# A change to a kernel

A Trainium2 kernel in Tile for eight cores. Each change is traced through the code before it is run; then its result is given, and at the end why.

## The inputs

From the reference program:

~~~python
kernel_name = 'mk_xattn_ffn_d1_seqx_r4_475a6a'
~~~

The reference program's inputs, by name, type and shape, before any split over the cores:

~~~text
x: bfloat16 [2, 512, 512]
ctx_2048: bfloat16 [2, 1024, 512]
L0_xattn_q_w: bfloat16 [512, 512]
L0_xattn_q_b: bfloat16 [512]
L0_xattn_k_w: bfloat16 [512, 512]
L0_xattn_k_b: bfloat16 [512]
L0_xattn_v_w: bfloat16 [512, 512]
L0_xattn_v_b: bfloat16 [512]
L0_xattn_k_img_w: bfloat16 [512, 512]
L0_xattn_k_img_b: bfloat16 [512]
L0_xattn_v_img_w: bfloat16 [512, 512]
L0_xattn_v_img_b: bfloat16 [512]
L0_xattn_o_w: bfloat16 [512, 512]
L0_xattn_o_b: bfloat16 [512]
L0_xattn_norm_q_w: bfloat16 [512]
L0_xattn_norm_k_w: bfloat16 [512]
L0_xattn_norm_k_img_w: bfloat16 [512]
L0_ffn_in_gamma: bfloat16 [512]
L0_ffn_in_beta: bfloat16 [512]
L0_ffn_agg_w: bfloat16 [512, 512]
L0_ffn_agg_b: bfloat16 [512]
L0_ffn_pn_gamma: bfloat16 [512]
L0_ffn_pn_beta: bfloat16 [512]
L0_ffn_d1_w: bfloat16 [512, 2048]
L0_ffn_d1_b: bfloat16 [2048]
L0_ffn_d2_w: bfloat16 [2048, 512]
L0_ffn_d2_b: bfloat16 [512]
L0_ffn_bc_w: bfloat16 [512, 512]
L0_ffn_bc_b: bfloat16 [512]
L0_ffn_gate_w: bfloat16 [512, 512]
L0_ffn_gate_b: bfloat16 [512]
L0_ffn_out_gamma: bfloat16 [512]
L0_ffn_out_beta: bfloat16 [512]
~~~

## The kernel

This version passes the check below.

~~~python
import math
import concourse.bass as bass
from concourse import mybir
from concourse.masks import make_identity
BF = mybir.dt.bfloat16
F32 = mybir.dt.float32
AF = mybir.ActivationFunctionType
ALU = mybir.AluOpType
AX = mybir.AxisListType
A8 = ("core_a", "core_b", "hbm")
A4 = ("core_b", "hbm")
def input_shard_spec():
    s = {"ctx_2048": ("core_a", None, None)}
    for n in ("q", "k", "v", "k_img", "v_img"):
        s[f"L0_xattn_{n}_w"] = (A4, None)
        s[f"L0_xattn_{n}_b"] = (A4,)
    for n in ("q", "k", "k_img"):
        s[f"L0_xattn_norm_{n}_w"] = (A4,)
    s["L0_ffn_d1_w"] = (None, A8)
    s["L0_ffn_d1_b"] = (A8,)
    s["L0_ffn_d2_w"] = (A8, None)
    return s
ERF_P = [-2.72614225801306e-10, 2.77068142495902e-08, -2.10102402082508e-06, -5.69250639462346e-05,
         -7.34990630326855e-04, -2.95459980854025e-03, -1.60960333262415e-02]
ERF_Q = [0.0, 0.0, -1.45660718464996e-05, -2.13374055278905e-04, -1.68282697438203e-03, -7.37332916720468e-03,
         -1.42647390514189e-02]
def kernel(tc, ins, outs):
    nc = tc.nc
    V, S, G, T = nc.vector, nc.scalar, nc.gpsimd, nc.tensor
    out = outs[0]
    X = lambda n: ins["L0_xattn_" + n]
    Fn = lambda n: ins["L0_ffn_" + n]
    with tc.sbuf_pool(name="sb", bufs=1) as sb, tc.psum_pool(name="psc", bufs=2) as psc, \
            tc.psum_pool(name="poz", bufs=1) as poz, tc.psum_pool(name="pm", bufs=2) as pm, tc.manual_schedule():
        _n = [0]
        def tl(shape, dt=F32, name=None):
            _n[0] += 1
            return sb.tile(shape, dt, name=(name or "t") + str(_n[0]))
        r_ss = tl([128, 8, 12], F32, "r_ss")
        r_al = tl([128, 8, 1], BF, "r_al")
        rst9 = [tl([128, 9, 8], F32, "rst9") for _ in range(4)]
        r_at = tl([128, 8, 64], BF, "r_at")
        r_fin = tl([128, 8, 512], BF, "r_fin")
        shared = [r_ss, r_al, r_at, r_fin]
        pm_i = [0]
        def bank(dt=F32):
            return pm.tile([128, 512 if dt == F32 else 1024], dt, name="m")
        with tc.collective(replica_groups=[list(range(8))], shared_outs=[t[:] for t in shared] + [t[:, 0:8, :] for t in rst9], sems=8) as cc:
            sems = list(cc.sems)
            ctx = tl([128, 8, 512], BF, "ctx")
            csrc = ins["ctx_2048"][0].rearrange("(t p) c -> p t c", p=128)
            wn = {}
            for n in ("k_img", "k", "q", "v_img", "v"):
                wn[n] = tl([128, 512], BF, "w" + n)
            vec = tl([45, 128], BF, "vec")
            row = lambda ap: ap.rearrange("(r f) -> r f", f=128)
            chunked = lambda ap: ap.rearrange("(t p) c -> p t c", p=128)
            one = lambda ap: ap.rearrange("(o f) -> o f", o=1)
            D = nc.sync.dma_start
            ident = tl([128, 128], BF, "ident")
            make_identity(nc, ident[:])
            vecK = tl([5, 128], BF, "vecK")
            vecA = tl([2, 128], BF, "vecA")
            xs = tl([128, 4, 512], BF, "xs")
            qb = tl([128, 128], BF, "qb")
            V.memset(qb[:], 0.0)
            bS = nc.sync.partition_id()
            xsrc = ins["x"][bass.ds(bS // 4, 1)].rearrange("o (t p) c -> p (o t) c", p=128)
            S.dma_start(out=wn["k_img"][:], in_=X("k_img_w")[:, :])
            S.dma_start(out=ctx[:, 0:2], in_=csrc[:, 0:2])
            D(out=xs[:, 0:2], in_=xsrc[:, 0:2])
            S.dma_start(out=wn["k"][:], in_=X("k_w")[:, :])
            D(out=xs[:, 2:4], in_=xsrc[:, 2:4])
            S.dma_start(out=ctx[:, 2:4], in_=csrc[:, 2:4])
            S.preload_act_table_set("natural_log_exp_and_others")
            G.dma_start(out=vecA[0:1, :], in_=row(X("k_b")[:]))
            G.dma_start(out=vecA[1:2, :], in_=row(X("k_img_b")[:]))
            D(out=ctx[:, 4:6], in_=csrc[:, 4:6])
            D(out=ctx[:, 6:8], in_=csrc[:, 6:8])
            D(out=wn["q"][:], in_=X("q_w")[:, :])
            D(out=wn["v_img"][:], in_=X("v_img_w")[:, :])
            D(out=wn["v"][:], in_=X("v_w")[:, :])
            G.dma_start(out=qb[0:1, :], in_=one(X("q_b")[:]))
            for r, ap in enumerate((X("norm_q_w"), X("norm_k_w"), X("norm_k_img_w"), X("v_b"), X("v_img_b"))):
                G.dma_start(out=vecK[r:r + 1, :], in_=row(ap[:]))
            own = tl([128, 4, 512], BF, "own")
            D(out=own[:], in_=chunked(X("o_w")[:, :]))
            for r, ap in ((0, Fn("d1_b")), (2, Fn("in_gamma")), (6, Fn("in_beta")), (10, Fn("agg_b")), (14, Fn("pn_gamma")),
                          (18, Fn("pn_beta")), (22, Fn("d2_b")), (26, X("o_b"))):
                k = ap.shape[0] // 128
                D(out=vec[r:r + k, :], in_=row(ap[:]))
            for b in range(2):
                D(out=vec[30 + 4 * b:34 + 4 * b, :], in_=ins["x"][b, 511, :].rearrange("(c f) -> c f", f=128))
            aggw = tl([128, 4, 512], BF, "aggw")
            D(out=aggw[:], in_=chunked(Fn("agg_w")[:, :]))
            d1 = tl([128, 4, 256], BF, "d1")
            D(out=d1[:], in_=chunked(Fn("d1_w")[:, :]))
            d2 = tl([128, 2, 512], BF, "d2")
            D(out=d2[:], in_=chunked(Fn("d2_w")[:, :]))
            rows = tl([1, 3, 512], BF, "rows")
            for i, ap in enumerate((X("o_b"), Fn("bc_b"), Fn("gate_b"))):
                D(out=rows[:, i], in_=one(ap[:]))
            bcw = tl([128, 4, 512], BF, "bcw")
            D(out=bcw[:], in_=chunked(Fn("bc_w")[:, :]))
            gw = tl([128, 4, 512], BF, "gw")
            D(out=gw[:], in_=chunked(Fn("gate_w")[:, :]))
            xres = tl([128, 512], BF, "xres")
            for b in range(2):
                D(out=xres[64 * b:64 * b + 64, :], in_=ins["x"][b, bass.ds(bS * 64, 64), :])
            og = tl([128, 512], BF, "og")
            D(out=og[:], in_=one(Fn("out_gamma")[:]).broadcast_to([128, 512]))
            ob = tl([128, 512], BF, "ob")
            D(out=ob[:], in_=one(Fn("out_beta")[:]).broadcast_to([128, 512]))
            ones = tl([128, 512], BF, "ones")
            V.memset(ones[:], 1.0)
            bV = V.partition_id()
            sq2 = tl([128, 128], F32, "sq2")
            V.memset(sq2[:], math.sqrt(2.0) / 512.0)
            onesm = tl([128, 128], BF, "onesm")
            V.memset(onesm[:], 1.0)
            V.memset(onesm[0:1, :], 0.0)
            ind = tl([128, 4], F32, "ind")
            V.memset(ind[:], 0.0)
            for h in range(4):
                V.memset(ind[32 * h:32 * h + 32, h:h + 1], 1.0)
            eps = tl([128, 2], F32, "eps")
            V.memset(eps[:, 0:1], 1e-6)
            V.memset(eps[:, 1:2], 1e-5)
            mhalf = tl([128, 2], F32, "mhalf")
            V.memset(mhalf[:], -0.5)
            onef = tl([1, 128], F32, "onef")
            V.memset(onef[:], 1.0)
            ep4 = tl([1, 16], F32, "ep4")
            V.memset(ep4[:], 0.0)
            V.memset(ep4[0:1, 2:4], 2e-6)
            sD0 = tl([128, 4, 2, 7], F32, "sD0")
            V.memset(sD0[:], 0.0)
            sC = tl([128, 4, 2, 7], F32, "sC")
            for i, v in enumerate(ERF_P):
                V.memset(sC[:, :, 0, i:i + 1], v)
            for i, v in enumerate(ERF_Q):
                V.memset(sC[:, :, 1, i:i + 1], v)
            sel = tl([2, 128], BF, "sel")
            G.memset(sel[:], 1.0)
            G.affine_select(out=sel[:], in_=sel[:], pattern=[[1, 128]], compare_op=ALU.is_ge, fill=0.0, base=0, channel_multiplier=-64)
            G.affine_select(out=sel[:], in_=sel[:], pattern=[[-1, 128]], compare_op=ALU.is_ge, fill=0.0, base=63, channel_multiplier=64)
            wps = bank()
            for _ in range(6):
                T.matmul(wps[:], ones[:, 0:128], ones[:], start=True, stop=True)
            tb = [0]
            def tbank():
                tb[0] += 1
                k = tb[0] % 4
                if k == 1:
                    return poz.tile([128, 1024], BF, name="O")
                if k == 3:
                    return poz.tile([128, 1024], BF, name="Z")
                return bank(BF)
            cpy = {"v": V.tensor_copy, "s": S.copy}
            wT = {}
            def wtrans(n, e):
                ps = tbank()
                for c in range(4):
                    T.transpose(ps[:, 128 * c:128 * c + 128], wn[n][:, 128 * c:128 * c + 128], ident[:])
                wT[n] = tl([128, 4, 128], BF, "wT" + n)
                cpy[e](wT[n][:].rearrange("p a b -> p (a b)"), ps[:, 0:512])
            ctxT = tl([128, 4, 1024], BF, "ctxT")
            def ctrans(p):
                for half in range(2):
                    ps = tbank()
                    for ci in range(2):
                        for t in range(2):
                            c = 2 * half + ci
                            T.transpose(ps[:, 256 * ci + 128 * t:256 * ci + 128 * t + 128], ctx[:, 2 * p + t, 128 * c:128 * c + 128], ident[:])
                    cpy["vs"[half]](ctxT[:, 2 * half:2 * half + 2, 256 * p:256 * p + 256], ps[:, 0:512].rearrange("p (a b) -> p a b", a=2))
            kT = tl([128, 1024], BF, "kT")
            kq = tl([128, 1024], BF, "kq")
            xn = tl([128, 4, 512], BF, "xn")
            bst = tl([128, 4, 6], F32, "bst")
            mv = tl([128, 4, 2], F32, "mv")
            lnt = tl([128, 4], F32, "lnt")
            rx = tl([128, 4], F32, "rx")
            xT = tl([128, 4, 512], BF, "xT")
            def xstats(t0):
                for t in (t0, t0 + 1):
                    V.bn_stats(bst[:, t], xs[:, t])
                for t in (t0, t0 + 1):
                    V.bn_aggr(mv[:, t], bst[:, t])
            def xnorm(t0):
                S.activation(lnt[:, t0:t0 + 2], mv[:, t0:t0 + 2, 1], AF.Ln, bias=eps[:, 1:2])
                S.activation(rx[:, t0:t0 + 2], lnt[:, t0:t0 + 2], AF.Exp, scale=-0.5)
                for t, e in ((t0, V), (t0 + 1, V)):
                    e.tensor_scalar(xn[:, t], xs[:, t], mv[:, t, 0:1], rx[:, t:t + 1], op0=ALU.subtract, op1=ALU.mult)
            def kevac(pp, lo, hi, o, bi, sq=True):
                n = hi - lo
                V.tensor_scalar(kT[:, lo:hi], pp[:, o:o + n], colA[:, bi:bi + 1], None, op0=ALU.add)
                if sq:
                    S.activation(kq[:, lo:hi], kT[:, lo:hi], AF.Square)
            vv = tl([128, 8, 128], BF, "vv")
            vim = tl([1, 128], BF, "vim")
            psV = []
            def vproj(hf):
                psV.append(psc.tile([128, 512], F32, name="sc"))
                for t in range(4 * hf, 4 * hf + 4):
                    w = "v_img" if t < 2 else "v"
                    for c in range(4):
                        T.matmul(psV[hf][:, 128 * (t % 4):128 * (t % 4) + 128], ctxT[:, c, 128 * t:128 * t + 128], wT[w][:, c], start=c == 0, stop=c == 3)
            def xbn(t):
                V.bn_stats(bst[:, t], xs[:, t])
            def xag(t0):
                for t in (t0, t0 + 1):
                    V.bn_aggr(mv[:, t], bst[:, t])
                S.activation(lnt[:, t0:t0 + 2], mv[:, t0:t0 + 2, 1], AF.Ln, bias=eps[:, 1:2])
                S.activation(rx[:, t0:t0 + 2], lnt[:, t0:t0 + 2], AF.Exp, scale=-0.5)
            def xap(t):
                V.tensor_scalar(xn[:, t], xs[:, t], mv[:, t, 0:1], rx[:, t:t + 1], op0=ALU.subtract, op1=ALU.mult)
            wtrans("k_img", "s")
            xbn(0)
            ctrans(0)
            wtrans("k", "s")
            xbn(1)
            xag(0)
            wp = psc.tile([128, 1024], F32, name="sc")
            for _ in range(5):
                T.matmul(wp[:, 0:256], ones[:, 0:128], ones[:, 0:256], start=True, stop=True)
            psv = tbank()
            T.transpose(psv[:, 0:2], vecA[:], ident[0:2, 0:2])
            colA = tl([128, 2], F32, "colA")
            V.tensor_copy(colA[:], psv[:, 0:2])
            xbn(2)
            ctrans(1)
            xbn(3)
            xag(2)
            ctrans(2)
            psA = psc.tile([128, 1024], F32, name="sc")
            for c in range(4):
                T.matmul(psA[:, 0:257], wT["k_img"][:, c], ctxT[:, c, 0:257], start=c == 0, stop=c == 3)
            kevac(psA, 0, 257, 0, 1, False)
            for c in range(4):
                T.matmul(psA[:, 512:767], wT["k"][:, c], ctxT[:, c, 257:512], start=c == 0, stop=c == 3)
            ctrans(3)
            kevac(psA, 257, 512, 512, 0, False)
            G.tensor_tensor(kq[:, 0:512], kT[:, 0:512], kT[:, 0:512], op=ALU.mult)
            wtrans("q", "s")
            wtrans("v_img", "s")
            xap(0)
            xap(1)
            psB = psc.tile([128, 512], F32, name="sc")
            for c in range(4):
                T.matmul(psB[:], wT["k"][:, c], ctxT[:, c, 512:1024], start=c == 0, stop=c == 3)
            wtrans("v", "s")
            xap(2)
            xap(3)
            V.tensor_scalar(kT[:, 512:1024], psB[:], colA[:, 0:1], None, op0=ALU.add)
            vproj(0)
            S.activation(kq[:, 512:1024], kT[:, 512:1024], AF.Square)
            for c in range(4):
                ps = tbank()
                for t in range(4):
                    T.transpose(ps[:, 128 * t:128 * t + 128], xn[:, t, 128 * c:128 * c + 128], ident[:])
                cpy["vs"[c % 2]](xT[:, c], ps[:, 0:512])
                if c == 1:
                    S.copy(vv[:, 0:4].rearrange("p a b -> p (a b)"), psV[0][:])
            vproj(1)
            psm = bank()
            for c in range(4):
                T.matmul(psm[0:1, 0:128], ctxT[:, c, 256:257], wT["v_img"][:, c], start=c == 0, stop=c == 3)
            V.tensor_copy(vim[:], psm[0:1, 0:128])
            pss = bank()
            for t in range(8):
                T.matmul(pss[:, t:t + 1], kq[:, 128 * t:128 * t + 128], ones[:, 0:1], start=True, stop=True)
            ssl = tl([128, 12], F32, "ssl")
            V.tensor_copy(ssl[:, 0:8], pss[:, 0:8])
            V.tensor_copy(vv[:, 4:8].rearrange("p a b -> p (a b)"), psV[1][:])
            psq = psc.tile([128, 1024], F32, name="sc")
            pq_ = lambda t: psq[:, 512 * (t // 2) + 128 * (t % 2):512 * (t // 2) + 128 * (t % 2) + 128]
            junk = tl([128, 512], BF, "junk")
            for t in range(4):
                o = pq_(t)
                T.matmul(o, ones[:, 0:128], qb[:], start=True, stop=False)
                for c in range(4):
                    T.matmul(o, xT[:, c, 128 * t:128 * t + 128], wT["q"][:, c], start=False, stop=c == 3)
            for t in range(4):
                S.activation(junk[:, 128 * t:128 * t + 128], pq_(t), AF.Square, accum_out=ssl[:, 8 + t:9 + t])
            n1 = cc.remote_dma_broadcast_einops(r_ss[:], ssl[:], remote_sem=sems[0], repeat="R p f -> S p R f")
            psv = bank(BF)
            T.transpose(psv[:, 0:5], vecK[:], ident[0:5, 0:5])
            colK = tl([128, 5], F32, "colK")
            V.tensor_copy(colK[:], psv[:, 0:5])
            V.memset(vv[0:1, 2, :], 0.0)
            wqk = tl([128, 2], F32, "wqk")
            for i in range(2):
                V.scalar_tensor_tensor(out=wqk[:, i:i + 1], in0=colK[:, 0:1], scalar=1.0 / math.sqrt(32.0), in1=colK[:, 1 + i:2 + i],
                                       op0=ALU.mult, op1=ALU.mult)
            indw = tl([128, 2, 4], F32, "indw")
            for i in range(2):
                V.tensor_scalar(indw[:, i], ind[:], wqk[:, i:i + 1], None, op0=ALU.mult)
            qbd = tl([128, 4], BF, "qbd")
            qbi = tl([128, 4], BF, "qbi")
            vb = tl([128, 1], F32, "vb")
            V.tensor_tensor(vb[:], colK[:, 3:4], colK[:, 4:5], op=ALU.add)
            oT = tl([128, 4, 512], BF, "oT")
            for c in range(4):
                ps = tbank()
                for t in range(4):
                    T.transpose(ps[:, 128 * t:128 * t + 128], own[:, t, 128 * c:128 * c + 128], ident[:])
                cpy["vs"[c % 2]](oT[:, c], ps[:, 0:512])
            cc.wait_inc(sems[0], n1, acquire=[r_ss[:]])
            sst = tl([128, 12], F32, "sst")
            V.reduce_sum(sst[:], r_ss[:, bass.ds((bV // 4) * 4, 4), :].rearrange("p r t -> p t r"), axis=AX.X)
            rl = tl([128, 12], F32, "rl")
            rs = tl([128, 12], F32, "rs")
            S.activation(rl[:], sst[:], AF.Ln, scale=1.0 / 512.0, bias=eps[:, 0:1])
            S.activation(rs[:], rl[:], AF.Exp, scale=-0.5)
            qs = tl([128, 4, 128], BF, "qs")
            V.tensor_tensor(qs[:].rearrange("p (a t) d -> p a t d", a=2), psq[:].rearrange("p (a t d) -> p a t d", a=2, d=128)[:, :, 0:2, :],
                            rs[:, 8:12].rearrange("p (a t) -> p a t", a=2).unsqueeze(3).broadcast_to([128, 2, 2, 128]), op=ALU.mult)
            psT = tbank()
            for t in range(4):
                T.transpose(psT[:, 128 * t:128 * t + 128], qs[:, t], ident[:])
            qT = tl([128, 512], BF, "qT")
            V.tensor_copy(qT[:], psT[:, 0:512])
            qm = tl([128, 4, 512], BF, "qm")
            qmi = tl([128, 4, 512], BF, "qmi")
            V.tensor_scalar(qbd[:], indw[:, 0], qT[:, 511:512], None, op0=ALU.mult)
            V.tensor_scalar(qbi[:], indw[:, 1], qT[:, 511:512], None, op0=ALU.mult)
            for h in range(4):
                V.tensor_scalar(qm[:, h], qT[:], indw[:, 0, h:h + 1], None, op0=ALU.mult)
            psO = {}
            aT = {}
            P = {}
            def scores(t, hp):
                ps = psc.tile([128, 1024], F32, name="sc")
                for i in range(2):
                    T.matmul(ps[:, 512 * i:512 * i + 512], kT[:, 128 * t:128 * t + 128], (qmi if t < 2 else qm)[:, 2 * hp + i, :], start=True, stop=True)
                if t == 2:
                    for i in range(2):
                        T.matmul(ps[0:1, 512 * i:512 * i + 512], kT[:, 256:257], qmi[:, 2 * hp + i, :], start=True, stop=True)
                p = tl([128, 1024], BF, "P")
                P[t, hp] = p
                return ps, p
            def expo(t, ps, p):
                S.activation(p[:], ps[:], AF.Exp, scale=rs[:, t:t + 1])
            def av(t, a, first, last, zz):
                if first and zz == 0:
                    psO[a] = (poz.tile([128, 512], F32, name="O"), poz.tile([128, 512], F32, name="Z"))
                d = psO[a][zz]
                for h in range(4):
                    p = P[t, h // 2][:, 512 * (h % 2):512 * (h % 2) + 512]
                    hs = slice(32 * h, 32 * h + 32)
                    if t == 2 and a == 0:
                        l, rr = (ones[0:1, 0:32] if zz else vim[0:1, hs]), p[0:1, :]
                    elif zz:
                        l, rr = (onesm if t == 2 else ones)[:, 0:32], p
                    else:
                        l, rr = vv[:, t, hs], p
                    T.matmul(d[hs, :], l, rr, start=first, stop=last, tile_position=(0, 32 * h), skip_group_check=True)
            def norm(a):
                o, z = psO[a]
                lz = tl([128, 512], F32, "lz")
                S.activation(lz[:], z[:], AF.Ln)
                S.activation(lz[:], lz[:], AF.Exp, scale=-1.0)
                res = tl([128, 512], F32, "aT")
                V.tensor_tensor(res[:], o[:], lz[:], op=ALU.mult)
                aT[a] = res
            bc8 = lambda a: a.unsqueeze(1).broadcast_to([128, 4, 2])
            gcol = lambda i: cols[:, i:i + 4].unsqueeze(2).broadcast_to([128, 4, 2])
            sqt = [tl([128, 4, 2, 2], F32, "sqt") for _ in range(2)]
            cols = tl([128, 45], F32, "cols")
            cs = tl([128, 2], F32, "cs")
            b1 = tl([128, 2], F32, "b1")
            bcs = tl([2, 512], BF, "bcs")
            rsq2 = math.sqrt(0.5)
            def fin_stats(sq, e_mm=True):
                V.scalar_tensor_tensor(out=sq[:, :, 1, :], in0=sq[:, :, 0, :], scalar=math.sqrt(2.0), in1=sq[:, :, 0, :], op0=ALU.mult, op1=ALU.mult)
            def stat_mm(sq):
                ps = bank()
                T.matmul(ps[:, 0:16], onef[:], ep4[:], start=True, stop=False)
                T.matmul(ps[:, 0:16], sq2[:], sq[:].rearrange("p c k b -> p (c k b)"), start=False, stop=True)
                return ps
            def var_of(ps):
                m4 = tl([128, 4], F32, "m4")
                var = tl([128, 2], F32, "var")
                V.reduce_sum(m4[:], ps[:, 0:16].rearrange("p (c k) -> p k c", c=4), axis=AX.X)
                for b in range(2):
                    V.scalar_tensor_tensor(out=var[:, b:b + 1], in0=m4[:, b:b + 1], scalar=m4[:, b:b + 1], in1=m4[:, 2 + b:3 + b],
                                           op0=ALU.mult, op1=ALU.subtract, reverse1=True)
                return m4, var
            def chain():
                psl = bank()
                for t in range(2, 8):
                    T.matmul(psl[:, 4 * t:4 * t + 4], kT[:, 128 * t:128 * t + 128], qbd[:], start=True, stop=True)
                for t in range(2):
                    T.matmul(psl[:, 4 * t:4 * t + 4], kT[:, 128 * t:128 * t + 128], qbi[:], start=True, stop=True)
                T.matmul(psl[0:1, 8:12], kT[:, 256:257], qbi[:], start=True, stop=True)
                sl = tl([128, 8, 4], F32, "sl")
                V.tensor_tensor(sl[:], psl[:, 0:32].rearrange("p (t h) -> p t h", h=4), rs[:, 0:8].unsqueeze(2).broadcast_to([128, 8, 4]), op=ALU.mult)
                pl = tl([128, 8, 4], BF, "pl")
                S.activation(pl[:], sl[:], AF.Exp)
                for h in range(4):
                    V.tensor_scalar(qmi[:, h], qT[:], indw[:, 1, h:h + 1], None, op0=ALU.mult)
                yield 0.0
                psa = bank()
                seqs = {0: [(0, 0), (1, 0), (2, 1)], 1: [(2, 2), (3, 0), (4, 0), (5, 0), (6, 0), (7, 0)]}
                for z in (1, 0):
                    for a in range(2):
                        ts = seqs[a]
                        for i, (t, m) in enumerate(ts):
                            st, sp = i == 0, i == len(ts) - 1
                            o = psa[:, 8 * z + 4 * a:8 * z + 4 * a + 4]
                            if m == 1:
                                T.matmul(o, ones[0:1, 0:128] if z else vim[:], pl[0:1, t, :], start=st, stop=sp)
                            else:
                                T.matmul(o, (onesm[:] if m == 2 else ones[:, 0:128]) if z else vv[:, t, :], pl[:, t, :], start=st, stop=sp)
                rz = tl([128, 2, 4], F32, "rz")
                rzf = rz[:].rearrange("p a h -> p (a h)")
                V.reciprocal(rzf, psa[:, 8:16])
                V.tensor_tensor(rz[:], rz[:], ind[:].unsqueeze(1).broadcast_to([128, 2, 4]), op=ALU.mult)
                V.tensor_tensor(rzf, psa[:, 0:8], rzf, op=ALU.mult)
                al0 = tl([128, 1], F32, "al0")
                V.reduce_sum(al0[:], rzf, axis=AX.X)
                al = tl([128, 1], BF, "al")
                V.tensor_tensor(al[:], al0[:], vb[:], op=ALU.add)
                n2 = cc.remote_dma_broadcast_einops(r_al[:], al[:], remote_sem=sems[1], repeat="R p f -> S p R f")
                yield 0.2
                psv = bank(BF)
                T.transpose(psv[:, 0:38], vec[0:38, :], ident[0:38, 0:38])
                V.tensor_copy(cols[:, 0:38], psv[:, 0:38])
                base = tl([128, 4, 2], F32, "base")
                V.tensor_tensor(base[:], cols[:, 30:38].rearrange("p (b c) -> p c b", c=4), gcol(26), op=ALU.add)
                yield 1.2
                cc.wait_inc(sems[1], n2, acquire=[r_al[:]])
                ps = bank()
                for oc in range(4):
                    for j in range(4):
                        T.matmul(ps[:, 2 * oc:2 * oc + 2], oT[:, j, 128 * oc:128 * oc + 128],
                                 r_al[:].rearrange("p (b j) o -> p j (b o)", j=4)[:, j, :], start=j == 0, stop=j == 3)
                sq = sqt[0]
                V.tensor_tensor(sq[:, :, 0, :], ps[:, 0:8].rearrange("p (c b) -> p c b", b=2), base[:], op=ALU.add)
                fin_stats(sq)
                yield 0.8
                ps = stat_mm(sq)
                m4, var = var_of(ps)
                w = tl([128, 2], F32, "w")
                V.tensor_scalar(w[:], var[:], 0.5 * (1 + 1e-6), 1e-11 - 1e-6 * (1 + 1e-6), op0=ALU.mult, op1=ALU.add)
                V.tensor_scalar(w[:], w[:], 1e-11, None, op0=ALU.max)
                r = tl([128, 2], F32, "r")
                G.tensor_tensor(r[:], w[:], mhalf[:], op=ALU.pow)
                m = tl([128, 2], F32, "m")
                V.tensor_scalar(m[:], m4[:, 0:2], rsq2, None, op0=ALU.mult)
                y = tl([128, 4, 2], F32, "y")
                V.tensor_tensor(y[:], sq[:, :, 0, :], bc8(m[:]), op=ALU.subtract)
                V.tensor_tensor(y[:], y[:], gcol(2), op=ALU.mult)
                yb = tl([128, 4, 2], BF, "yb")
                V.tensor_tensor(y[:], y[:], bc8(r[:]), op=ALU.mult)
                V.tensor_tensor(yb[:], y[:], gcol(6), op=ALU.add)
                gb = tl([128, 4, 2], BF, "gb")
                V.tensor_copy(gb[:], cols[:, 14:22].rearrange("p (g c) -> p c g", c=4))
                yield 2.6
                pf = bank()
                for hc in range(2):
                    for c in range(4):
                        T.matmul(pf[:, 2 * hc:2 * hc + 2], d1[:, c, 128 * hc:128 * hc + 128], gb[:, c, :], start=c == 0, stop=c == 3)
                ps = bank()
                for oc in range(4):
                    for c in range(4):
                        T.matmul(ps[:, 2 * oc:2 * oc + 2], aggw[:, c, 128 * oc:128 * oc + 128], yb[:, c, :], start=c == 0, stop=c == 3)
                V.tensor_scalar(cs[:], pf[:, 0:4].rearrange("p (h g) -> p g h", g=2)[:, 0], rsq2, None, op0=ALU.mult)
                V.tensor_tensor(b1[:], pf[:, 0:4].rearrange("p (h g) -> p g h", g=2)[:, 1], cols[:, 0:2], op=ALU.add)
                V.tensor_scalar(b1[:], b1[:], rsq2, None, op0=ALU.mult)
                sq = sqt[1]
                V.tensor_tensor(sq[:, :, 0, :], ps[:, 0:8].rearrange("p (c b) -> p c b", b=2), gcol(10), op=ALU.add)
                for s in range(4):
                    tg = tl([128, 4, 2], BF, "tg")
                    fin_stats(sq)
                    V.tensor_tensor(tg[:], sq[:, :, 0, :], gcol(14), op=ALU.mult)
                    yield 0.9 if s == 0 else 0.5
                    ps = stat_mm(sq)
                    pd = bank()
                    for hc in range(2):
                        for c in range(4):
                            T.matmul(pd[:, 2 * hc:2 * hc + 2], d1[:, c, 128 * hc:128 * hc + 128], tg[:, c, :], start=c == 0, stop=c == 3)
                    m4, var = var_of(ps)
                    r = tl([128, 2], F32, "r")
                    G.tensor_tensor(r[:], var[:], mhalf[:], op=ALU.pow)
                    pd3 = pd[:, 0:4].rearrange("p (h b) -> p h b", b=2)
                    pre = tl([128, 2, 2], F32, "pre")
                    for b in range(2):
                        V.scalar_tensor_tensor(out=pre[:, :, b], in0=cs[:], scalar=m4[:, b:b + 1], in1=pd3[:, :, b],
                                               op0=ALU.mult, op1=ALU.subtract, reverse1=True)
                    nxt = rst9[s]
                    V.tensor_tensor(nxt[:, 8, :].rearrange("p (c b) -> p c b", b=2), sq[:, :, 0, :], gcol(22), op=ALU.add)
                    zs = tl([128, 2, 2], F32, "zs")
                    for b in range(2):
                        V.scalar_tensor_tensor(out=zs[:, :, b], in0=pre[:, :, b], scalar=r[:, b:b + 1], in1=b1[:], op0=ALU.mult, op1=ALU.add)
                    zf = zs[:].rearrange("p h b -> p (h b)")
                    zc = tl([128, 4], F32, "zc")
                    V.tensor_scalar(zc[:], zf, 4.0, -4.0, op0=ALU.min, op1=ALU.max)
                    zcb = zc[:].unsqueeze(2).unsqueeze(3).broadcast_to([128, 4, 2, 6])
                    V.tensor_tensor(sD0[:, :, :, 1:7], zcb, zcb, op=ALU.mult)
                    zh = tl([128, 4], F32, "zh")
                    V.tensor_scalar(zh[:], zf, rsq2, None, op0=ALU.mult)
                    pq = tl([128, 4, 2, 7], F32, "pq")
                    fl = lambda a: a.rearrange("p a b c -> p (a b c)")
                    V.tensor_tensor_scan(fl(pq[:]), fl(sD0[:]), fl(sC[:]), 0.0, op0=ALU.mult, op1=ALU.add)
                    rq = tl([128, 4], F32, "rq")
                    V.reciprocal(rq[:], pq[:, :, 1, 6])
                    u = tl([128, 4], F32, "u")
                    V.tensor_tensor(u[:], zc[:], pq[:, :, 0, 6], op=ALU.mult)
                    V.tensor_tensor(u[:], u[:], rq[:], op=ALU.mult)
                    gl = tl([128, 2, 2], BF, "gl")
                    V.scalar_tensor_tensor(out=gl[:].rearrange("p h b -> p (h b)"), in0=u[:], scalar=1.0, in1=zh[:], op0=ALU.add, op1=ALU.mult)
                    yield 3.4
                    ps = bank()
                    for oc in range(4):
                        for hc in range(2):
                            T.matmul(ps[:, 2 * oc:2 * oc + 2], d2[:, hc, 128 * oc:128 * oc + 128], gl[:, hc, :], start=hc == 0, stop=hc == 1)
                    o = tl([128, 8], F32, "po")
                    V.tensor_copy(o[:], ps[:, 0:8])
                    n = cc.remote_dma_broadcast_einops(nxt[:, 0:8, :], o[:], remote_sem=sems[2 + s], repeat="R p f -> S p R f")
                    yield 1.6
                    cc.wait_inc(sems[2 + s], n, acquire=[nxt[:]])
                    sq = sqt[s % 2]
                    V.reduce_sum(sq[:, :, 0, :], nxt[:].rearrange("p r (c b) -> p c b r", b=2), axis=AX.X)
                thb = tl([128, 4, 2], BF, "thb")
                V.tensor_copy(thb[:], sq[:, :, 0, :])
                yield 0.4
                ps = bank()
                T.matmul(ps[0:2, :], ones[0:1, 0:2], rows[:, 1], start=True, stop=False)
                for c in range(4):
                    T.matmul(ps[0:2, :], thb[:, c, :], bcw[:, c], start=False, stop=c == 3)
                V.tensor_copy(bcs[:], ps[0:2, :])
            def rowstats(src, e):
                st = tl([128, 6], F32, "st")
                V.bn_stats(st[:], src)
                m = tl([128, 2], F32, "m")
                V.bn_aggr(m[:], st[:])
                r = tl([128, 1], F32, "r")
                V.tensor_scalar(r[:], m[:, 1:2], e, None, op0=ALU.add)
                r2 = tl([128, 1], F32, "r")
                G.tensor_tensor(r2[:], r[:], mhalf[:, 0:1], op=ALU.pow)
                return m, r2
            ep = {}
            def bulk():
                units = [(t, hp) for t in (3, 4, 5, 6, 7, 2, 0, 1) for hp in range(2)]
                pend = []
                for (t, hp) in units:
                    ps, p = scores(t, hp)
                    expo(t, ps, p)
                    if pend:
                        pend.pop(0)()
                    if hp == 1:
                        if t == 2:
                            def f1(z):
                                av(2, 1, False, True, z)
                            def f2():
                                f1(1)
                                norm(1)
                            pend += [lambda: f1(0), f2]
                            pend += [lambda: (av(2, 0, True, False, 0), av(2, 0, True, False, 1))]
                        elif t < 2:
                            pend += [lambda t=t: av(t, 0, False, t == 1, 0), lambda t=t: av(t, 0, False, t == 1, 1)]
                        else:
                            pend += [lambda t=t: av(t, 1, t == 3, False, 0), lambda t=t: av(t, 1, t == 3, False, 1)]
                    yield 1.05
                for f in pend:
                    f()
                norm(0)
                S.preload_act_table_set("sigmoid_and_others")
                V.tensor_tensor(aT[0][:], aT[0][:], aT[1][:], op=ALU.add)
                at = tl([128, 512], BF, "at")
                V.tensor_scalar(at[:], aT[0][:], vb[:], None, op0=ALU.add)
                n7 = cc.remote_dma_broadcast_einops(r_at[:], at[:].rearrange("p (s f) -> p s f", s=8), remote_sem=sems[6], rearrange="R p S f -> S p R f")
                x1 = psc.tile([128, 512], F32, name="sc")
                ep["x1"] = x1
                for b in range(2):
                    T.matmul(x1[64 * b:64 * b + 64, :], ident[:, 64 * b:64 * b + 64], xres[:], start=True, stop=False,
                             tile_position=(0, 64 * b), skip_group_check=True)
                for b in range(2):
                    T.matmul(x1[64 * b:64 * b + 64, :], ones[0:1, 0:64], rows[:, 0], start=False, stop=False,
                             tile_position=(0, 64 * b), skip_group_check=True)
                yield 3.5
                cc.wait_inc(sems[6], n7, acquire=[r_at[:]])
                for j in range(4):
                    for b in range(2):
                        T.matmul(x1[64 * b:64 * b + 64, :], r_at[:, 4 * b + j, :], oT[:, j], start=False, stop=j == 3,
                                 tile_position=(0, 64 * b), skip_group_check=True)
                m, r = rowstats(x1[:], 1e-5)
                y = tl([128, 512], BF, "y")
                V.tensor_scalar(y[:], x1[:], m[:, 0:1], r[:], op0=ALU.subtract, op1=ALU.mult)
                ep["y"] = y
                yield 3.5
                ps = poz.tile([128, 1024], BF, name="O")
                for c in range(4):
                    T.transpose(ps[:, 128 * c:128 * c + 128], y[:, 128 * c:128 * c + 128], ident[:])
                yT = tl([128, 4, 128], BF, "yT")
                S.copy(yT[:].rearrange("p a b -> p (a b)"), ps[:, 0:512])
                yield 1.0
                pg = poz.tile([128, 512], F32, name="Z")
                T.matmul(pg[:], ones[0:1, 0:128], rows[:, 2], start=True, stop=False)
                for c in range(4):
                    T.matmul(pg[:], yT[:, c], gw[:, c], start=False, stop=c == 3)
                gt = tl([128, 512], F32, "gt")
                S.activation(gt[:], pg[:], AF.Sigmoid)
                ep["gt"] = gt
            ga, gb_ = chain(), bulk()
            ta, tb_ = 0.0, 0.6
            ea = eb = False
            while not (ea and eb):
                if not ea and (eb or ta <= tb_):
                    try:
                        ta += next(ga)
                    except StopIteration:
                        ea = True
                else:
                    try:
                        tb_ += next(gb_)
                    except StopIteration:
                        eb = True
            x1, y, gt = ep["x1"], ep["y"], ep["gt"]
            pb = psc.tile([128, 512], F32, name="sc")
            T.matmul(pb[:], sel[:], bcs[:], start=True, stop=True)
            V.tensor_tensor(gt[:], gt[:], pb[:], op=ALU.mult)
            V.tensor_tensor(gt[:], gt[:], y[:], op=ALU.add)
            m, r = rowstats(gt[:], 1e-6)
            V.tensor_scalar(gt[:], gt[:], m[:, 0:1], r[:], op0=ALU.subtract, op1=ALU.mult)
            V.tensor_tensor(gt[:], gt[:], og[:], op=ALU.mult)
            V.tensor_tensor(gt[:], gt[:], ob[:], op=ALU.add)
            fin = tl([128, 512], BF, "fin")
            V.tensor_tensor(fin[:], gt[:], x1[:], op=ALU.add)
            n8 = cc.remote_dma_broadcast_einops(r_fin[:], fin[:], remote_sem=sems[7], repeat="R p f -> S p R f")
            cc.wait_inc(sems[7], n8, acquire=[r_fin[:]])
        for b in range(2):
            (nc.sync if b else S).dma_start(out=out[b].rearrange("(r p) f -> p r f", p=64), in_=r_fin[64 * b:64 * b + 64])
~~~

## The check

Each version is built for the chip and then run in the instruction-level simulator with its race detector on. The run must end, and the outputs must be finite and agree with the reference within bounds. A version can fail by a data race, a semaphore race, a deadlock, NaN or inf, wrong values, a read of memory that it has not written, or a refusal by the build. The simulator fills memory that was never written with NaN and refuses most reads of bytes that still belong to an earlier tile. Tile gives a tile its slot at its first write; tiles of one tag take their slots in the order in which the code first writes them, while other ready work may be reordered; a deadlock over slots is found when the kernel is built.

## Change 1, to the kernel above

~~~diff
--- before.py
+++ after.py
@@ -214,6 +214,9 @@
                 S.activation(rx[:, t0:t0 + 2], lnt[:, t0:t0 + 2], AF.Exp, scale=-0.5)
             def xap(t):
                 V.tensor_scalar(xn[:, t], xs[:, t], mv[:, t, 0:1], rx[:, t:t + 1], op0=ALU.subtract, op1=ALU.mult)
+            def warm(ps, k):
+                for _ in range(k):
+                    T.matmul(ps[:, 0:256], ones[:, 0:128], ones[:, 0:256], start=True, stop=True)
             wtrans("k_img", "s")
             xbn(0)
             ctrans(0)
@@ -305,6 +308,7 @@
                 for t in range(4):
                     T.transpose(ps[:, 128 * t:128 * t + 128], own[:, t, 128 * c:128 * c + 128], ident[:])
                 cpy["vs"[c % 2]](oT[:, c], ps[:, 0:512])
+            warm(psc.tile([128, 1024], F32, name="sc"), 12)
             cc.wait_inc(sems[0], n1, acquire=[r_ss[:]])
             sst = tl([128, 12], F32, "sst")
             V.reduce_sum(sst[:], r_ss[:, bass.ds((bV // 4) * 4, 4), :].rearrange("p r t -> p t r"), axis=AX.X)
@@ -316,6 +320,7 @@
             V.tensor_tensor(qs[:].rearrange("p (a t) d -> p a t d", a=2), psq[:].rearrange("p (a t d) -> p a t d", a=2, d=128)[:, :, 0:2, :],
                             rs[:, 8:12].rearrange("p (a t) -> p a t", a=2).unsqueeze(3).broadcast_to([128, 2, 2, 128]), op=ALU.mult)
             psT = tbank()
+            warm(poz.tile([128, 512], F32, name="O"), 6)
             for t in range(4):
                 T.transpose(psT[:, 128 * t:128 * t + 128], qs[:, t], ident[:])
             qT = tl([128, 512], BF, "qT")
@@ -331,6 +336,7 @@
             P = {}
             def scores(t, hp):
                 ps = psc.tile([128, 1024], F32, name="sc")
+                warm(ps, 1)
                 for i in range(2):
                     T.matmul(ps[:, 512 * i:512 * i + 512], kT[:, 128 * t:128 * t + 128], (qmi if t < 2 else qm)[:, 2 * hp + i, :], start=True, stop=True)
                 if t == 2:
@@ -355,6 +361,20 @@
                     else:
                         l, rr = vv[:, t, hs], p
                     T.matmul(d[hs, :], l, rr, start=first, stop=last, tile_position=(0, 32 * h), skip_group_check=True)
+            lazy = []
+            def norm_img():
+                o, z = psO[0]
+                oc = tl([128, 512], F32, "oc")
+                zc_ = tl([128, 512], F32, "zc_")
+                V.tensor_copy(oc[:], o[:])
+                V.tensor_copy(zc_[:], z[:])
+                res = tl([128, 512], F32, "aT")
+                def part(q):
+                    c = slice(128 * q, 128 * q + 128)
+                    V.reciprocal(zc_[:, c], zc_[:, c])
+                    V.tensor_tensor(res[:, c], oc[:, c], zc_[:, c], op=ALU.mult)
+                lazy.extend(lambda q=q: part(q) for q in range(4))
+                aT[0] = res
             def norm(a):
                 o, z = psO[a]
                 lz = tl([128, 512], F32, "lz")
@@ -399,7 +419,7 @@
                 S.activation(pl[:], sl[:], AF.Exp)
                 for h in range(4):
                     V.tensor_scalar(qmi[:, h], qT[:], indw[:, 1, h:h + 1], None, op0=ALU.mult)
-                yield 0.0
+                yield 1.25
                 psa = bank()
                 seqs = {0: [(0, 0), (1, 0), (2, 1)], 1: [(2, 2), (3, 0), (4, 0), (5, 0), (6, 0), (7, 0)]}
                 for z in (1, 0):
@@ -422,13 +442,13 @@
                 al = tl([128, 1], BF, "al")
                 V.tensor_tensor(al[:], al0[:], vb[:], op=ALU.add)
                 n2 = cc.remote_dma_broadcast_einops(r_al[:], al[:], remote_sem=sems[1], repeat="R p f -> S p R f")
-                yield 0.2
+                yield 0.3
                 psv = bank(BF)
                 T.transpose(psv[:, 0:38], vec[0:38, :], ident[0:38, 0:38])
                 V.tensor_copy(cols[:, 0:38], psv[:, 0:38])
                 base = tl([128, 4, 2], F32, "base")
                 V.tensor_tensor(base[:], cols[:, 30:38].rearrange("p (b c) -> p c b", c=4), gcol(26), op=ALU.add)
-                yield 1.2
+                yield 2.6
                 cc.wait_inc(sems[1], n2, acquire=[r_al[:]])
                 ps = bank()
                 for oc in range(4):
@@ -438,7 +458,7 @@
                 sq = sqt[0]
                 V.tensor_tensor(sq[:, :, 0, :], ps[:, 0:8].rearrange("p (c b) -> p c b", b=2), base[:], op=ALU.add)
                 fin_stats(sq)
-                yield 0.8
+                yield 0.9
                 ps = stat_mm(sq)
                 m4, var = var_of(ps)
                 w = tl([128, 2], F32, "w")
@@ -456,7 +476,7 @@
                 V.tensor_tensor(yb[:], y[:], gcol(6), op=ALU.add)
                 gb = tl([128, 4, 2], BF, "gb")
                 V.tensor_copy(gb[:], cols[:, 14:22].rearrange("p (g c) -> p c g", c=4))
-                yield 2.6
+                yield 2.5
                 pf = bank()
                 for hc in range(2):
                     for c in range(4):
@@ -474,7 +494,7 @@
                     tg = tl([128, 4, 2], BF, "tg")
                     fin_stats(sq)
                     V.tensor_tensor(tg[:], sq[:, :, 0, :], gcol(14), op=ALU.mult)
-                    yield 0.9 if s == 0 else 0.5
+                    yield 1.1 if s == 0 else 0.5
                     ps = stat_mm(sq)
                     pd = bank()
                     for hc in range(2):
@@ -518,7 +538,7 @@
                     o = tl([128, 8], F32, "po")
                     V.tensor_copy(o[:], ps[:, 0:8])
                     n = cc.remote_dma_broadcast_einops(nxt[:, 0:8, :], o[:], remote_sem=sems[2 + s], repeat="R p f -> S p R f")
-                    yield 1.6
+                    yield 1.8
                     cc.wait_inc(sems[2 + s], n, acquire=[nxt[:]])
                     sq = sqt[s % 2]
                     V.reduce_sum(sq[:, :, 0, :], nxt[:].rearrange("p r (c b) -> p c b r", b=2), axis=AX.X)
@@ -542,7 +562,7 @@
                 return m, r2
             ep = {}
             def bulk():
-                units = [(t, hp) for t in (3, 4, 5, 6, 7, 2, 0, 1) for hp in range(2)]
+                units = [(t, hp) for t in range(8) for hp in range(2)]
                 pend = []
                 for (t, hp) in units:
                     ps, p = scores(t, hp)
@@ -550,22 +570,17 @@
                     if pend:
                         pend.pop(0)()
                     if hp == 1:
-                        if t == 2:
-                            def f1(z):
-                                av(2, 1, False, True, z)
-                            def f2():
-                                f1(1)
-                                norm(1)
-                            pend += [lambda: f1(0), f2]
-                            pend += [lambda: (av(2, 0, True, False, 0), av(2, 0, True, False, 1))]
-                        elif t < 2:
-                            pend += [lambda t=t: av(t, 0, False, t == 1, 0), lambda t=t: av(t, 0, False, t == 1, 1)]
+                        if t < 2:
+                            pend += [lambda t=t: av(t, 0, t == 0, False, 0), lambda t=t: av(t, 0, t == 0, False, 1)]
+                        elif t == 2:
+                            pend += [lambda: (av(2, 0, False, True, 0), av(2, 0, False, True, 1), norm_img()), lambda: None,
+                                     lambda: av(2, 1, True, False, 0), lambda: (av(2, 1, False, False, 1) if False else av(2, 1, True, False, 1))]
                         else:
-                            pend += [lambda t=t: av(t, 1, t == 3, False, 0), lambda t=t: av(t, 1, t == 3, False, 1)]
-                    yield 1.05
+                            pend += [lambda t=t: av(t, 1, False, t == 7, 0), lambda t=t: av(t, 1, False, t == 7, 1)]
+                    yield 1.02
                 for f in pend:
                     f()
-                norm(0)
+                norm(1)
                 S.preload_act_table_set("sigmoid_and_others")
                 V.tensor_tensor(aT[0][:], aT[0][:], aT[1][:], op=ALU.add)
                 at = tl([128, 512], BF, "at")
~~~

### Trace

1. Hunks in order.
   - `warm(ps, k)` is added: k matmuls of `ones` into `ps[:, 0:256]`.
   - A new "sc" tile gets 12 warm matmuls before the `sems[0]` wait.
   - A new "O" tile gets 6 warm matmuls after `psT = tbank()`.
   - `scores` warms its own `ps` once.
   - `lazy` and `norm_img` are added, with SBUF tiles `oc`, `zc_` and `res`.
   - The chain's yields change: 0.0 to 1.25, 0.2 to 0.3, 1.2 to 2.6, 0.8 to 0.9, 2.6 to 2.5, 0.9 to 1.1, 1.6 to 1.8.
   - `bulk` takes t in order 0..7, its `pend` entries are rebuilt, its yield becomes 1.02, and the tail calls `norm(1)` in place of `norm(0)`.

2. The first warm tile. Tag "sc" has `bufs=2`, and its largest tile is [128, 1024] fp32, which is 4096 bytes or two banks. The last "sc" tiles before it are `psV[1]` and `psq`. Does the new tile take `psq`, which `qs` still has to read? Slots go in first-write order, so the new tile follows `psV[1]`, whose last reader is `V.tensor_copy(vv[:, 4:8]..., psV[1][:])`. That copy is written earlier and waits on nothing from the new tile. `psq` keeps its slot until `qs`, after which the first `scores` tile can have it. No cycle forms here.

3. The "O" warm tile is made between `psT = tbank()` and the first write of `psT`. If `psT` were also tag "O", the two first writes would swap order against the tile() calls. Counting `tbank` calls: k_img 1; ctrans(0) 2, 3; k 4; psv 5; ctrans(1) 6, 7; ctrans(2) 8, 9; ctrans(3) 10, 11; q 12; v_img 13; v 14; the xT loop 15 to 18; the oT loop 19 to 22; `psT` 23. 23 % 4 is 3, so `psT` is tag "Z". The "O" holder before is call 21, copied out into `oT` by `cpy["vs"[c % 2]]`. Different tags, so the swap question falls away.

4. Operands of `warm`: stationary `ones[:, 0:128]`, moving `ones[:, 0:256]`, both bf16 and written by `V.memset(ones[:], 1.0)`. The output is 256 fp32 columns, 1024 bytes, inside one bank. In `scores` the next matmuls use `start=True` on columns 0:512 and 512:1024. The Trainium skill's PSUM page says such a first matmul clears the bits of the bank and overwrites, and that PSUM writes from TensorE land in issue order. The warm values therefore never reach `expo`.

5. Is `qmi` ready now that t = 0 comes first? Start: `ta = 0.0`, `tb_ = 0.6`, so the chain runs first. Its first segment ends with the four writes to `qmi[:, h]`, then `yield 1.25`. 1.25 > 0.6, so the first bulk unit (0,0) is traced after `qmi`. The read has its writer ahead of it.

6. The `pend` queue by hand. Units (0,0) and (0,1) pop nothing; after (0,1) two entries are pushed. (1,0) pops `av(0, 0, True, False, 0)`, which creates `psO[0]`; (1,1) pops the `zz = 1` entry, and two more go in. (2,0) and (2,1) pop the t = 1 entries, then four are pushed. (3,0) pops `av(2,0,False,True,0)`, `av(2,0,False,True,1)` and `norm_img()`. (3,1) pops `None`'s lambda and pushes t = 3's pair. (4,0) pops `av(2, 1, True, False, 0)`, which creates `psO[1]`. (4,1) pops the conditional expression, which evaluates `av(2, 1, True, False, 1)`. From there t = 3 runs at (5,0) and (5,1), t = 4 at (6,0) and (6,1), t = 5 at (7,0) and (7,1), and the tail loop flushes t = 6 and then t = 7 with `last=True`. Every group has one start and one stop per 32-row output.

7. Slots of "O" and "Z" with `bufs=1`: `psO[1]` needs both freed from `psO[0]`. In `norm_img`, `V.tensor_copy(oc[:], o[:])` and `V.tensor_copy(zc_[:], z[:])` are the last readers and are traced before `psO[1]` is first written. The copies depend only on finished matmuls. No cycle over slots.

8. Now `norm_img`'s result. `res = tl([128, 512], F32, "aT")` makes a fresh tile, with its own name through the counter in `tl`. Inside `norm_img` the only writes to it are in `part(q)`: `V.tensor_tensor(res[:, c], oc[:, c], zc_[:, c], op=ALU.mult)`. Who calls `part`? `lazy.extend(lambda q=q: part(q) for q in range(4))` stores four closures. Then `aT[0] = res`.

9. Does anything take closures out of `lazy`? The name stands in `lazy = []` and in `lazy.extend(...)`. The bulk loop has `if pend: pend.pop(0)()`, and the tail has `for f in pend: f()`. Both walk `pend`, a different list local to `bulk`. The chain does not name `lazy`, and neither does the code after the generators. The kernel is printed in full and the diff adds no other use. The four parts are never traced, so no instruction writes `res` before its first read.

10. The consumer: after `norm(1)`, `V.tensor_tensor(aT[0][:], aT[0][:], aT[1][:], op=ALU.add)` reads all of `aT[0]`. `norm(1)` writes only its own tile and sets `aT[1]`. The removed `norm(0)` was what wrote the old `aT[0]`. Hence this add's `in0` is memory with no earlier writer; the add itself is the tile's first write and gives it its slot. Nothing about timing can alter that. The bytes hold the NaN fill of the simulator, and would go through `at` into `r_at` if the read were let through.

11. Remaining places. The yield changes only alter interleaving; each send still precedes its `cc.wait_inc` with the same semaphore, and all cores trace the same order. `x1` holds one "sc" slot and `pb` can use the other. SBUF growth is `oc` and `zc_` at 2048 bytes each, less one `lz`, a small sum. The builder might refuse a read of a tile without a slot at build time; the printed lines do not show that.

12. Weighing: slots, banks, accumulation groups and waits close. The certain fault on every schedule is the undrained `lazy` list, leaving `aT[0]` unwritten at the add. NaN downstream is its consequence, and comes later than the read. The forecast is a read of never-written memory.

Verdict before the run: it reads memory that it has not written, or goes out of bounds (chance of passing: 2 in 100).

### Result

The version read memory that it had not written, or went out of bounds.

~~~text
concourse.bass_interp.WorkerFailure: Worker process crashed during simulation: 1 (exit code 1), 2 (exit code 1), 3 (exit code 1), 4 (exit code 1), 5 (exit code 1), 6 (exit code 1), 7 (exit code 1), 8 (exit code 1)
Worker 1 raised RuntimeError: Attempt to read data for sbuf tensor aT104_747 (id: 109) accessed memory that's uninitialized
(The other workers' errors are in this exception's `raised`, and on stderr.)
~~~

## Trying a fix

Steps 8 to 10 found this fault. The message's `aT104_747` is a tile named "aT": the `res` that `norm_img` puts in `aT[0]`, not written before the final add reads it. All eight workers crashed. The repair must run all four stored parts before that add.

~~~diff
--- before.py
+++ after.py
@@ -570,4 +570,6 @@
                     if pend:
                         pend.pop(0)()
+                    if lazy:
+                        lazy.pop(0)()
                     if hp == 1:
                         if t < 2:
~~~

`norm_img()` runs in unit (3,0), so the four parts run in units (3,0), (3,1), (4,0) and (4,1), before the add. They fill columns 0 to 511 from SBUF copies, so no PSUM slot is held longer, and no tile is added. The eight new Vector instructions should order cleanly. What remains is a later fault that the crash hid, in the new interleaving or the end of the chain. Chance of passing: 90 in 100.

The patched version passed the check.

The run confirms that calling the four stored parts closes the read of unwritten memory, and that no later fault was hidden behind it in the simulator; the patched version was not run on a chip. The patch cures the fault and gives up no part of the change. Ten units run from (3,0) to (7,1) and four suffice. A loop over `lazy` beside `for f in pend:` would also do.

## Why change 1 failed

A stored closure emits no instruction until it is called; the rule comes from the code, where tracing `part(q)` is what makes its two Vector instructions exist. Before the change, `norm(0)` wrote its result directly, ahead of the add.

The result would be wrong on a chip too (not run): no instruction would compute the image half, so the add would take leftover SBUF bytes, and `at` would carry them to every core through `r_at`.

The trace in hindsight. Steps 8 to 10 decided it, and they hold. The count of `tbank` calls in step 3 gives 23 for `psT` and tag "Z", and the `pend` pops in step 6 come out as written. Step 11 left open whether the build would refuse the tile; the result settles that, since the build finished and the simulator stopped at the read. Step 10's NaN stayed a consequence: the read was refused first. The patched version passed, so no second fault stood behind this one in the check. No step rested on left-out lines.

To carry over. When a change moves a tile's writes into closures kept in a list, find the code that calls the entries of that list, under whatever name, and check that every entry the read needs is called before the first read of the tile.
